# A change to a kernel

A Trainium2 kernel in raw Bass. Each change is traced through the code before it is run; then its result is given, and at the end why.

## The inputs

From the reference program:

~~~python
kernel_name = 'mk_adaln_ffn_d2_seqx_r4_87d449'
~~~

The reference program's inputs, by name, type and shape:

~~~text
x: float32 [64, 64, 1024]
cond_128: float32 [64, 128]
fside_S_0: float32 [64]
L0_cond_weight: float32 [64, 16, 9]
L0_cond_c_weight: float32 [64, 128]
L0_ffn_weight: float32 [1024, 1024]
L1_cond_W0: float32 [128, 128]
L1_cond_b0: float32 [128]
L1_cond_W1: float32 [128, 128]
L1_cond_b1: float32 [128]
L1_cond_W2: float32 [128, 8]
L1_cond_b2: float32 [8]
L1_cond_weight: float32 [8, 64, 64, 1]
L1_cond_bias_k: float32 [8, 64]
L1_ffn_W: float32 [1024, 1024]
L1_ffn_b: float32 [1024]
L1_ffn_A: float32 [1024, 32]
L1_ffn_Bmat: float32 [32, 1024]
L1_ffn_LiMEs: float32 [8, 32]
~~~

## The kernel

This version passes the check below. Parts that the changes do not touch are left out, as marked.

~~~python
from contextlib import ExitStack
import numpy as np
import concourse.bass as bass
from concourse import mybir
F32 = mybir.dt.float32
F16 = mybir.dt.float16
BF16 = mybir.dt.bfloat16
U32 = mybir.dt.uint32
I32 = mybir.dt.int32
ALU = mybir.AluOpType
ACT = mybir.ActivationFunctionType
AX = mybir.AxisListType
P = 128
B, CH, L = 64, 64, 1024
GRP, CG = 4, 16
TAPS = 9
PH = 8
MB = L // PH
MW = MB + 1
NT = B // 2
NL = L // P
HALF = L // 2
NK, HID = 8, 128
R, E = 32, 8
ZR = R + E
NTOK = B * CH
NANCH = NTOK // 2
NJ = NANCH // P
ZW = 64 + ZR
QMAX = 127.0
HALF_BIAS = 1536.0
MAGIC = 12582912.0 + 0x6600
# ... lines 33 to 40 left out
PACK = {}
PACK_W = 0
for _name, _n in (("condT", B), ("w_ctx", GRP * P), ("fside", GRP), ("mw0", HID), ("mw1", HID), ("mw2", NK), ("mb01", 2), ("mb2", NK),
                  ("w8", NL * E), ("a", NL * R), ("limes", R), ("mixb", CH), ("limes4", 4 * R)):
    PACK[_name] = slice(PACK_W, PACK_W + _n)
    PACK_W += _n
PACK_1 = PACK["w8"].start
def program(nc, x, x_phases, conv_taps, pack, w_nat, w_rows, w_q, mix_w, w_b, b_ffn, out):
    ctx = ExitStack()
    with ctx:
        ctx.enter_context(nc.allow_non_contiguous_dma(reason="small weights"))
        def sb(name, shape, dt):
            return ctx.enter_context(nc.sbuf_tensor(name, shape, dt))
        sems = {}
        def sem(name):
            if name not in sems:
                sems[name] = ctx.enter_context(nc.semaphore(name))
            return sems[name]
        def wait(eng, name, val):
            if val > 0:
                eng.wait_ge(sem(name), val)
        ffn_wT = sb("ffn_wT", [P, 2, NL, L], F16)
        wq_nat = ffn_wT[:, :, :, :].rearrange("p a c l -> p (a c l)").bitcast(F32)
# ... lines 64 to 70 stand in the diff
        mixT = sb("mixT", [P, NT, P], F32)
        mix_flat = mixT[:, :, :].rearrange("p a t -> p (a t)").bitcast(F16)
        zT = sb("zT", [P, NTOK], F32)
        agg = zT[:, 0:CH * 32].rearrange("b (i o) -> b i o", i=CH)
        x_in = sb("x_in", [P, 3, L], F32)
        x_ph = sb("x_ph", [P, 3, GRP * 2 * MW], F32)
        yb = sb("yb", [P, 2, 8, MB], F32)
        yv = sb("yv", [P, 8, MB], F32)
        yq_both = sb("yq_both", [P, 2, L], BF16)
        yq = yv[:, :, :].bitcast(F16).rearrange("p s (m w) -> p s m w", w=2)[:, :, :, 0]
        yqT = yq_both[:, :, :].rearrange("p a (s m) -> p a s m", s=PH)
        f_both = sb("f_both", [P, 2, L], F16)
        f16 = f_both[:, 0, :]
        abs_junk = f_both[:, 1, :].bitcast(BF16)
        x1 = sb("x1", [P, 2, L], F32)
        wst = sb("wst", [P, 2, L], F32)
        wsc_b = sb("wsc_b", [P, L], F32)
        bias_b = sb("bias_b", [P, L], F32)
        wsum_b = sb("wsum_b", [P, L], F32)
        row_bias = sb("row_bias", [P, L], F32)
        b_rank = row_bias[0:R, :]
        ident = sb("ident", [P, P], F32)
        identb = sb("identb", [P, P], BF16)
        identh = sb("identh", [P, P], F16)
        ones16 = sb("ones16", [P, 1], F16)
        ones_b = sb("ones_b", [P, P], BF16)
        conv_w = sb("conv_w", [P, GRP, 16 * CG], F32)
        pk = sb("pk", [P, PACK_W], F32)
        b_flat = sb("b_flat", [P, 256], F32)
        kw_flat = sb("kw_flat", [P, 256], F32)
        bias_flat = sb("bias_flat", [P, NL], F32)
        ybias = sb("ybias", [P, B, GRP], F32)
        agg_b = sb("agg_b", [B, CH], F32)
        mixb_row = sb("mixb_row", [NT, P], F32)
        row_ends = sb("row_ends", [NT, 3, P], F16)
        w_ends = sb("w_ends", [NL, 2, P], F16)
        b_ends = sb("b_ends", [P, 2, NL], F16)
        h0 = sb("h0", [HID, B], F32)
        h1 = sb("h1", [HID, B], F32)
# ... lines 110 to 117 stand in the diff
        wq_inv = sb("wq_inv", [P, NL], F32)
        z_w = sb("z_w", [P, NL, ZW], F16)
        z_col = sb("z_col", [P, 1], F32)
        scal = sb("scal", [P, 1], F32)
        s_max = sb("s_max", [P, 7], F32)
        s_top = sb("s_top", [7, 1], F32)
        s_exp = sb("s_exp", [P, 6], F32)
        s_up = sb("s_up", [P, 6], F32)
        s_down = sb("s_down", [P, 6], F32)
        w_part = sb("w_part", [P, NL], F32)
        w_sum = sb("w_sum", [P, NL], F32)
        w_max = sb("w_max", [P, 1], F32)
        w_top = sb("w_top", [1, 1], F32)
        w_exp = sb("w_exp", [P, 1], F32)
        w_up = sb("w_up", [P, 1], F32)
        w_down = sb("w_down", [P, 1], F32)
        rowmax = sb("rowmax", [P, 8], F32)
        chanmax = sb("chanmax", [8, CG], F32)
        chanmax_rep = sb("chanmax_rep", [8, PH, CG], F32)
        yscale = sb("yscale", [P, 8], F32)
        yinv = sb("yinv", [P, 8], F32)
        tok_junk = sb("tok_junk", [P, 8], F32)
# ... lines 140 to 148 left out
        b_parts = sb("b_parts", [3 * R + 5, L], F16)
# ... lines 150 to 157 left out
        pair_top = sb("pair_top", [P, PAIRS], F32)
        pair_inv = sb("pair_inv", [P, KEPT], F32)
        ratio = sb("ratio", [P, KEPT], F32)
        gsm = sb("gsm", [P, 6, NJ], F32)
        gmx = sb("gmx", [P, 8], F32)
        g_top = sb("g_top", [2, 1], F32)
        gate = yb[:, 0, :, :].rearrange("p n (j e) -> p n j e", e=E)
        top8 = yv[:, 0, :].rearrange("p (j e) -> p j e", e=E)
        gateT = wsc_b[:, 0:P]
        ps = ctx.enter_context(nc.psum_tensor("ps", [P, 8 * 512], F32))
        def bank(n, k=1):
            return ps[:, n * 512:(n + k) * 512]
        ps_conv, ps_mix, ps_tr, ps_small, ps_dense = bank(0, 2), bank(2, 2), bank(4), bank(5), bank(6, 2)
        ps_trh = ps_tr.bitcast(F16)
        ps_g = bank(2, 4)
        agg_dram = nc.dram_tensor("agg_scratch", [2, B, CH, 32], F32, kind="Internal").ap()
        ends_dram = nc.dram_tensor("ends_scratch", [3, NT, P], F16, kind="Internal").ap()
        rows_dram = nc.dram_tensor("rows_scratch", [4, L], F16, kind="Internal").ap()
        aggb_dram = nc.dram_tensor("aggb_scratch", [B * CH], F32, kind="Internal").ap()
        x1_dram = nc.dram_tensor("x1_scratch", [NT, P, L], F32, kind="Internal").ap()
        x2_dram = nc.dram_tensor("x2_scratch", [KEPT, P, L], F32, kind="Internal").ap()
        def acc_bank(t, h):
# ... lines 180 to 185 stand in the diff
            return bank(6 + h) if n % 2 == 0 else bank(h)
        def delta_bank(n, h):
            return bank(2 + 2 * (n % 2) + h)
        def pair_banks(j):
            return bank(6 + j % 2), bank(0), bank(7 - j % 2)
        def x2_slot(n):
            return (KEPT + n) % RING
        def xb(n):
            s = n % NXB
            if s == 0:
                return x_ph[:, 2, 0:L]
            if s < 4:
                return x_in[:, s - 1, :]
            return x1[:, s - 4, :] if s < 6 else wst[:, s - 6, :]
        stage_b = (row_bias[:, :], conv_w[:, :, :].rearrange("p g n -> p (g n)"))
        def t_stage(q, r):
            return wst[:, r, :] if q % 2 == 0 else stage_b[r]
        t_homes = (x_ph[:, :, :].rearrange("p s n -> p (s n)")[:, 0:2 * L].bitcast(F16), wqT_flat[:, NTOK:2 * NTOK],
                   mix_flat[:, 0:4 * L], mix_flat[:, 4 * L:8 * L])
        def t_home(q):
            return t_homes[q].rearrange("p (w r n) -> p w r n", w=2, r=2)
        def x_sum(i):
            return (bias_b, wsum_b)[i]
        s_homes = ((yq_both[:, :, :].rearrange("p a n -> p (a n)").bitcast(F16), f_both[:, :, :].rearrange("p a n -> p (a n)")),
                   (stage_b[1].bitcast(F16), wsc_b[:, :].bitcast(F16)))
        def s_home(j, i):
            return s_homes[j % 2][i].rearrange("p (s a n) -> p s a n", s=2, a=2)
        x_t = x.rearrange("(t b) c l -> t (b c) l", b=2)
        out_t = out.rearrange("(t b) c l -> t (b c) l", b=2)
        block = ctx.enter_context(nc.Block())
        @block.sync
        def _(sp):
            def load_wq(o):
                sp.dma_start(wq_nat[:, o * L:(o + 1) * L], w_q[o * P:(o + 1) * P, :]).then_inc(sem(f"wq_loaded{o}"), 16)
            def load_phases(t):
                wait(sp, "conv_ready", t - 2)
                sp.dma_start(x_ph[:, t % 3, :], x_phases[t]).then_inc(sem(f"ph_loaded{t % 3}"), 16)
            def load_x(t):
                wait(sp, "x1_ready", 2 * (t - 2))
                sp.dma_start(x_in[:, t % 3, :], x_t[t]).then_inc(sem(f"x_loaded{t % 3}"), 16)
            load_wq(0)
            sp.dma_start(pk[:, 0:PACK_1], pack[:, 0:PACK_1]).then_inc(sem("pack1_loaded"), 16)
            load_wq(1)
# ... lines 229 to 237 stand in the diff
            load_phases(1)
            load_wq(5)
            sp.dma_start(b_flat[:, :], w_b.rearrange("r (a l) -> (r a) l", a=4)).then_inc(sem("flat_loaded"), 16)
            sp.dma_start(kw_flat[:, :], mix_w.rearrange("k o i a -> (k o i a)").rearrange("(p n) -> p n", p=P)).then_inc(sem("flat_loaded"), 16)
            sp.dma_start(bias_flat[:, :], b_ffn.rearrange("(p n) -> p n", n=NL)).then_inc(sem("flat_loaded"), 16)
            load_wq(6)
            load_wq(7)
            load_x(0)
            load_phases(2)
            load_x(1)
            sp.dma_start(b_rank, w_b).then_inc(sem("b_loaded"), 16)
            load_phases(3)
            load_x(2)
            sp.wait_ge(sem("agg_ready"), 4)
            for h in range(2):
                sp.dma_start(agg_dram[h], agg[h * B:(h + 1) * B]).then_inc(sem("scratch_saved"), 16)
            sp.wait_ge(sem("scratch_saved"), 32)
            sp.wait_ge(sem("mixT_zeroed"), 2)
            for h in range(2):
                for e in range(2):
                    sp.dma_start(mixT[e * CH:(e + 1) * CH, :, e * CH + 32 * h:e * CH + 32 * h + 32],
                                 agg_dram[h].rearrange("(t e) i o -> e i t o", e=2)[e]).then_inc(sem("mixT_loaded"), 16)
            sp.wait_ge(sem("agg_b_ready"), 1)
            sp.dma_start(aggb_dram.rearrange("(b o) -> b o", o=CH), agg_b[:, :]).then_inc(sem("scratch_saved"), 16)
            sp.wait_ge(sem("scratch_saved"), 48)
            sp.dma_start(zT[64:ZW, :], aggb_dram.rearrange("(a n) -> a n", a=1).to_broadcast([ZR, NTOK])).then_inc(sem("agg_b_loaded"), 16)
# ... lines 264 to 318 left out
            for c in range(1, NT + 3):
# ... lines 320 to 333 left out
                if c == 2:
                    sp.dma_start(bias_b[:, :], b_ffn.rearrange("(a l) -> a l", a=1).to_broadcast([P, L])).then_inc(sem("bias_loaded"), 16)
# ... lines 336 to 352 left out
            fetch_x2(7)
            fetch_x1(6)
            fetch_x1(7)
            fetch_x2(8)
            fetch_x2(9)
            sp.wait_ge(sem("row_ends_ready"), 3)
            for i in range(3):
                sp.dma_start(ends_dram[i], row_ends[:, i, :]).then_inc(sem("scratch_saved"), 16)
            sp.wait_ge(sem("scratch_saved"), 128)
            for row, i in ((0, 0), (1, 0), (2, 1), (3, 2), (4, 2)):
                sp.dma_start(z_parts[3 * R + row:3 * R + row + 1, :], ends_dram[i:i + 1].rearrange("a t p -> a (t p)")).then_inc(sem("z_rows_loaded"), 16)
            for n in range(8, NT, 2):
                if n + 2 < NT:
                    fetch_x2(n + 2)
                    fetch_x2(n + 3)
                fetch_x1(n)
                fetch_x1(n + 1)
        @block.tensor
        def _(pe):
            mm, tr = nc.tensor.matmul, nc.tensor.transpose
            def wq_transposed(o):
                pe.wait_ge(sem("wq_rounded"), o + 1)
# ... lines 375 to 380 stand in the diff
                last.then_inc(sem("wqT_psum"), 1)
            def wq_scales_out(h):
                pe.wait_ge(sem("wq_rounded"), 4 * h + 4)
# ... lines 384 to 402 stand in the diff
                wait(pe, f"ph_loaded{t % 3}", 16 * (t // 3 + 1))
                wait(pe, "yb_ready", t)
                xp = x_ph[:, t % 3, :].rearrange("p (g b m) -> p g b m", g=GRP, b=2)
                lo, hi = slice(0, P // 2), slice(P // 2, P)
                here, there = slice(0, MB), slice(1, MW)
                def part(g, o, k, w, view, first=False, last=False):
                    return mm(ps_conv[o, g * 2 * MB:(g + 1) * 2 * MB], conv_w[k, g, w.start + o.start:w.start + o.stop], xp[k, g, :, view],
                              start=first, stop=last, skip_group_check=True)
                for g in range(GRP):
                    if g == 2 and t > 3:
                        wait(pe, "f_ready", 2 * t - 4)
                    part(g, lo, slice(0, P), slice(P, 2 * P), here, first=g % 2 == 0)
                    part(g, hi, slice(0, P), slice(0, P), there, first=g % 2 == 0)
                for g in range(2):
                    part(g, lo, hi, slice(0, P), there, last=g == 1)
                    part(g + 2, lo, lo, slice(0, P), there, last=g == 1)
                    part(g, hi, lo, slice(P, 2 * P), here, last=g == 1)
                    last = part(g + 2, hi, hi, slice(P, 2 * P), here, last=g == 1)
                last.then_inc(sem("conv_ready"), 1)
            def z_done(c):
                return max(2 * (c // 2) - 4, 0)
            def row_total(t):
# ... lines 425 to 428 left out
                mm(ps_small[:, 140:141], ones_b[:, :], top, start=True, stop=True).then_inc(sem("total_psum"), 1)
            def tokens_out(t):
                wait(pe, "yv_ready", t + 1)
                wait(pe, "yqT_ready", t)
                if t == 0:
                    pe.wait_ge(sem("agg_ready"), 4)
                for s in range(8):
                    last = tr(ps_trh[:, s * P:(s + 1) * P], yq[:, s, :], identh[:, :])
                last.then_inc(sem("yqT_psum"), 1)
            def mix(t):
# ... lines 439 to 442 left out
                for k in range(NL):
                    for j in range(2):
                        for e in range(2):
                            b, l = slice(e * CH, (e + 1) * CH), k * P + j * 64
                            last = mm(bank(2 + e)[j * 64:(j + 1) * 64, k * CH:(k + 1) * CH], x1[b, t % 2, l:l + 64], mixT[b, t, b],
                                      start=True, stop=True)
                last.then_inc(sem("mix_ready"), 2)
            def int_product(t, h, lo=0, hi=PH):
                if lo == 0:
                    wait(pe, "yqT_ready", t + 1)
                    wait(pe, "f_ready", 2 * t - 1 + h)
                    if t == 0:
                        pe.wait_ge(sem("wqT_ready"), 4 * h + 4)
# ... lines 456 to 460 left out
                for p in range(lo, hi):
                    last = mm(acc_bank(t, h), yqT[:, t % 2, p, :], wqT[:, p, h * HALF:(h + 1) * HALF], start=p == 0, stop=p == PH - 1)
                if hi == PH:
                    last.then_inc(sem("acc_ready"), 1)
            def max_rows(t):
                wait(pe, "rowmax_ready", t + 1)
                wait(pe, "bound_ready", 2 * (t - 3) + 1)
                tr(ps_small[0:8, 0:P], rowmax[:, :], ident[:, :]).then_inc(sem("rowmaxT_ready"), 1)
            def max_back(t):
                wait(pe, "chanmax_ready", t + 1)
                tr(ps_small[:, 128:136], chanmax_rep[:, :, :].rearrange("p a c -> p (a c)"), ident[0:8, 0:8]).then_inc(sem("max_psum"), 1)
            def z_bias_sums():
                pe.wait_ge(sem("z_w_ready"), 1)
                for n, c in ((0, 0), (1, 64)):
                    for k in range(NL):
                        last = mm(bank(7)[64:ZW, 0:1], z_w[:, k, c:c + ZR], ones16[:, 0:1],
                                  start=n == 0 and k == 0, stop=n == 1 and k == NL - 1)
                last.then_inc(sem("z_col_psum"), 1)
            def rank_pair(t):
# ... lines 480 to 487 left out
                for k in range(NL):
                    mm(rank[0:ZW, 0:2 * P], z_w[:, k, :], x2_cols[:, s:s + 2, 0, k, :], start=k == 0, stop=False, skip_group_check=True)
                for k in range(NL):
                    o = 64 * (k % 2)
                    last = mm(rank[o:o + ZR, 0:2 * P], z_w[:, k, 0:ZR], x2_cols[:, s:s + 2, 1, k, :],
                              start=False, stop=k >= NL - 2, skip_group_check=True)
                last.then_inc(sem("z_psum"), 1)
            anchors = zT.rearrange("p (j a e) -> p j a e", a=P, e=2)
            def logits_out(j):
                wait(pe, "z_ready", 2 * j + 2)
                if j == 0:
                    pe.wait_ge(sem("gate_w_ready"), 1)
                    pe.wait_ge(sem("limesT_ready"), 1)
                o = 256 + j * 2 * E
                return mm(ps_small[:, o:o + 2 * E], anchors[0:ZR, j, :, 1], gate_w[:, :], start=True, stop=True)
            def dense(n, h, lo=0, hi=NL):
# ... lines 504 to 513 left out
                    wait(pe, "folded", 2 * n - 3 + h)
                o = dense_bank(n, h)
                for k in range(lo, hi):
                    for i, (a, w) in enumerate(((0, 0), (0, 1), (1, 0))):
                        last = mm(o, x2_cols[:, x2_slot(n), a, k, :], ffn_wT[:, w, k, h * HALF:(h + 1) * HALF],
                                  start=k == 0 and i == 0, stop=k == NL - 1 and i == 2)
                if hi == NL:
                    last.then_inc(sem("dense_ready"), 1)
            def warm(n):
                for _ in range(n):
                    mm(bank(3)[:, 0:P], identb[:, :], identb[:, :], start=True, stop=True)
            pe.wait_ge(sem("ident_ready"), 2)
            warm(24)
            pe.wait_ge(sem("pack1_loaded"), 16)
            for g in range(GRP):
                last = mm(ps_small[:, 128 + g * B:128 + (g + 1) * B], pk[:, PACK["w_ctx"]][:, g * P:(g + 1) * P],
                          pk[:, PACK["condT"]], start=True, stop=True)
            last.then_inc(sem("ctx_psum"), 1)
            mm(bank(2)[:, 0:B], pk[:, PACK["mw0"]], pk[:, PACK["condT"]], start=True, stop=True).then_inc(sem("mlp_psum"), 1)
            warm(4)
            pe.wait_ge(sem("h_act"), 1)
            mm(bank(2)[:, 64:64 + B], pk[:, PACK["mw1"]], h0[:, :], start=True, stop=True).then_inc(sem("mlp_psum"), 1)
# ... lines 536 to 558 stand in the diff
            tokens_out(0)
            wq_scales_out(0)
            max_back(1)
            wq_transposed(5)
            wq_transposed(6)
            int_product(0, 0)
            wq_transposed(7)
            wq_scales_out(1)
            pe.wait_ge(sem("s_max_ready"), 7)
            pe.wait_ge(sem("yinv_ready"), 2)
            tr(ps_small[0:7, 160:288], s_max[:, :], ident[:, :]).then_inc(sem("s_top_psum"), 1)
            conv(2)
            pe.wait_ge(sem("s_top_ready"), 1)
            mm(ps_small[:, 300:307], s_top[:, 0:1].to_broadcast([7, P]), ident[0:7, 0:7], start=True, stop=True).then_inc(sem("s_top_psum"), 1)
            int_product(0, 1)
            tokens_out(1)
            pe.wait_ge(sem("s_scale_ready"), 1)
            max_rows(2)
            max_back(2)
            logits_at = {c: [] for c in range(W_BOUND + 2, NT)}
            j = 0
            for c in logits_at:
# ... lines 581 to 583 left out
            for c in range(3, NT):
                conv(c)
                mix(c - 3)
                if c == W_BOUND + 1:
                    wait(pe, "yinv_ready", c)
                    pe.wait_ge(sem("w_top_ready"), 1)
                    mm(ps_small[:, 300:301], w_top[:, 0:1].to_broadcast([1, P]), ident[0:1, 0:1], start=True, stop=True).then_inc(sem("w_top_psum"), 1)
# ... lines 591 to 606 left out
                if c == W_BOUND:
                    pe.wait_ge(sem("w_max_ready"), 1)
                    wait(pe, "yinv_ready", c + 1)
                    tr(ps_small[0:1, 160:288], w_max[:, :], ident[:, :]).then_inc(sem("w_top_psum"), 1)
# ... lines 611 to 614 left out
                if c == W_TURN:
                    pe.wait_ge(sem("w_sum_ready"), NL)
                    tr(rank_bank(0)[0:NL, 256:256 + P], w_sum[:, :], ident[:, :]).then_inc(sem("w_top_psum"), 1)
# ... lines 618 to 645 left out
            tr(ps_small[0:2, 0:P], gmx[:, 0:2], ident[:, :]).then_inc(sem("g_top_psum"), 1)
            dense(2, 0, 3, 6)
            pe.wait_ge(sem("g_top_ready"), 1)
            mm(ps_small[:, 128:130], g_top[:, 0:1].to_broadcast([2, P]), ident[0:2, 0:2], start=True, stop=True).then_inc(sem("g_top_psum"), 1)
# ... lines 650 to 653 left out
            tr(ps_g[:, 0:P], gate[:, 7, :, :].rearrange("p j e -> p (j e)"), ident[:, :]).then_inc(sem("gateT_psum"), 1)
            dense(3, 0, 3, 8)
            pe.wait_ge(sem("gateT_ready"), 1)
            for i in range(4):
                for k in range(4):
                    q = slice(k * 32, (k + 1) * 32)
                    last = mm(bank(2 + k)[0:R, i * P:(i + 1) * P], limes_n[q, i, :], gateT[q, :], start=True, stop=True)
            last.then_inc(sem("pmix_psum"), 1)
# ... lines 662 to 664 left out
            tr(ps_small[0:NT, 0:R], z_max[:, :], ident[0:R, 0:R]).then_inc(sem("z_top_psum"), 1)
            dense(4, 1, 0, 4)
            pe.wait_ge(sem("z_top_ready"), 1)
            for i in range(2):
                last = mm(ps_small[:, 128 + i * NT:128 + (i + 1) * NT], z_col4[:, i:i + 1].to_broadcast([NT, P]), ident[0:NT, 0:NT], start=True, stop=True)
            last.then_inc(sem("z_top_psum"), 1)
            dense(4, 1, 4, 8)
            def delta(n):
# ... lines 673 to 679 left out
                for h in range(2):
                    last = mm(delta_bank(n, h), z_parts[:, t * P:(t + 1) * P], b_parts[:, h * HALF:(h + 1) * HALF], start=True, stop=True)
                last.then_inc(sem("delta_ready"), 1)
# ... lines 683 to 690 left out
            def product(b, left, right, fresh):
                for k in range(4):
                    for i, (a, w) in enumerate(((0, 0), (0, 1), (1, 0))):
                        last = mm(b, left(a, k), right(w, k), start=fresh and k == 0 and i == 0, stop=k == 3 and i == 2, skip_group_check=True)
                last.then_inc(sem("prod_ready"), 1)
# ... lines 696 to 726 left out
                product(sum_c, x2_part(n1, 1), w_part_of(1, 0), True)
                for n in deltas[5]:
                    delta(n)
                pe.wait_ge(sem("pair_folded"), 7 * j + 5)
                product(sum_a, x2_part(n2, 1), t_part(1, 0), False)
            dense(5, 0)
            dense(5, 1)
            pair(0, ((0, 1), (2,), (3,), (4,), (5,), ()))
            for j in range(1, PAIRS - 1):
                pair(j, ((2 * j + 4,), (2 * j + 5,), (), (), (), ()))
            pair(PAIRS - 1, ((), (NT - 4,), (), (NT - 3,), (NT - 2,), (NT - 1,)))
        @block.scalar
        def _(act):
            A = nc.scalar.activation
            def wq_out(o):
                act.wait_ge(sem("wqT_psum"), o + 1)
                A(wqT[:, :, o * P:(o + 1) * P], bank(6 + o % 2).bitcast(F16).rearrange("p (e c) -> p e c", e=PH),
                  ACT.Copy, bias=-HALF_BIAS).then_inc(sem("wqT_ready"), 1)
            def wsc_out(h):
                act.wait_ge(sem("wsc_psum"), h + 1)
                A(wsc_b[:, h * HALF:(h + 1) * HALF], bank(2 + h), ACT.Copy).then_inc(sem("wsc_ready"), 1)
# ... lines 748 to 754 stand in the diff
                wait(act, "x1sum_ready", t)
                wait(act, "w_abs_ready", min(t + 3 - W_ABS, NL))
                wait(act, "w_sum_ready", min(t + 3 - W_SUMS, NL))
                A(abs_junk[:, :], x1[:, t % 2, :], ACT.Abs, accum_out=x1sum[:, t % 2:t % 2 + 1]).then_inc(sem("x1sum_ready"), 1)
            def tokens_sb(t):
                wait(act, "yqT_psum", t + 1)
                wait(act, "acc_ready", 2 * (t - 1))
                A(yqT[:, t % 2, :, :].rearrange("m p (s c) -> m s p c", s=8),
                  ps_trh.rearrange("m (s p c) -> m s p c", s=8, p=PH), ACT.Copy, bias=-HALF_BIAS).then_inc(sem("yqT_ready"), 1)
            def high(t, h):
                wait(act, "mix_ready", 2 * t + 1 + h)
                if h == 0:
                    wait(act, "t_ready", 2 * t + 2)
                    if t >= RING:
                        act.wait_ge(sem("z_psum"), (t - RING) // 2 + 1)
                        act.wait_ge(sem(f"x2_moved{t % RING}"), 16 * (t // RING))
                A(x2_cols[:, t % RING, 0, :, h * CH:(h + 1) * CH], bank(2 + h).rearrange("p (c t) -> p c t", c=NL),
                  ACT.Copy, scale=t_up[:, t % 4:t % 4 + 1]).then_inc(sem("hi_ready"), 1)
            def scale_rows(t):
                wait(act, "yinv_ready", t + 1)
                wait(act, "yqT_psum", t)
                for s in range(8):
                    last = A(yv[:, s, :], yb[:, t % 2, s, :], ACT.Copy, scale=yinv[:, s:s + 1], bias=MAGIC)
                last.then_inc(sem("yv_ready"), 1)
            def w_abs(k):
                act.wait_ge(sem(f"w_loaded{k % 2}"), 16 * (k // 2 + 1))
                act.wait_ge(sem("x1sum_ready"), k + W_ABS - 2)
                A(abs_junk[:, :], wst[:, k % 2, :], ACT.Abs, accum_out=w_part[:, k:k + 1]).then_inc(sem("w_abs_ready"), 1)
            def w_sums(k):
                act.wait_ge(sem("ws_loaded"), 16 * (k + 1))
                act.wait_ge(sem("x1sum_ready"), k + W_SUMS - 2)
                A(abs_junk[:, :], row_bias[:, :], ACT.Copy, accum_out=w_sum[:, k:k + 1]).then_inc(sem("w_sum_ready"), 1)
            def w_high(k):
                act.wait_ge(sem("w_scale_ready"), 2)
                act.wait_ge(sem(f"w_loaded{k % 2}"), 16 * ((NL + k) // 2 + 1))
                A(ffn_wT[:, 0, k, :], wst[:, k % 2, :], ACT.Copy, scale=w_up[:, 0:1]).then_inc(sem("w_hi_ready"), 1)
            def t_scale(q, rs=(0, 1)):
                act.wait_ge(sem(f"t_loaded{q % 2}"), 32 * (q // 2 + 1))
                for r in rs:
                    A(t_stage(q, r), t_stage(q, r), ACT.Copy, scale=w_up[:, 0:1]).then_inc(sem("t_scaled"), 1)
            def t_high(q):
# ... lines 796 to 802 left out
                for r in range(2):
                    A(t_home(q)[:, 0, r, :], t_stage(q, r), ACT.Copy).then_inc(sem("t_hi_ready"), 1)
            def normalized(n):
# ... lines 806 to 809 left out
                A(cols, cols, ACT.Copy, scale=ratio[:, t:t + 1]).then_inc(sem("norm_ready"), 1)
            def s_high(j):
                wait(act, "prod_ready", 7 * (j - 2) + 5 if j >= 2 else 0)
                if j == 0:
                    act.wait_ge(sem("acc_ready"), 2 * NT)
                    act.wait_ge(sem("x1_ready"), 2 * NT)
                if j == 1:
                    act.wait_ge(sem("t_lo_ready"), 8)
                    act.wait_ge(sem("pmix_psum"), 1)
                for i in (1, 0):
                    act.wait_ge(sem("s_sum_ready"), 6 * j + (4 if i else 6))
                    A(s_home(j, i)[:, :, 0, :], x_sum(i)[:, :].rearrange("p (s n) -> p s n", s=2), ACT.Copy).then_inc(sem("s_hi_ready"), 1)
            def z_bias(k):
                if k == 0:
                    act.wait_ge(sem("agg_b_loaded"), 32)
                    act.wait_ge(sem("z_col_ready"), 1)
                cols = zT[64:ZW, k * 1024:(k + 1) * 1024]
                A(cols, cols, ACT.Copy, scale=z_col[64:ZW, :]).then_inc(sem("z_bias_ready"), 1)
            mb01 = pk[:, PACK["mb01"]]
            act.wait_ge(sem("mlp_psum"), 1)
            A(h0[:, :], bank(2)[:, 0:B], ACT.Gelu, bias=mb01[:, 0:1]).then_inc(sem("h_act"), 1)
            act.wait_ge(sem("mlp_psum"), 2)
            A(h1[:, :], bank(2)[:, 64:64 + B], ACT.Gelu, bias=mb01[:, 1:2]).then_inc(sem("h_act"), 1)
            act.wait_ge(sem("att_logits_ready"), 2)
# ... lines 834 to 852 stand in the diff
            wsc_out(0)
            wq_out(5)
            wq_out(6)
            scale_rows(1)
            wq_out(7)
            wsc_out(1)
            tokens_sb(1)
            scale_rows(2)
            act.wait_ge(sem("s_scale_ready"), 2)
            act.wait_ge(sem("z_w_zeroed"), 1)
            A(z_w[:, :, 0:R], pk[:, PACK["a"]].rearrange("p (k r) -> p k r", k=NL), ACT.Copy, scale=s_up[:, 1:2]).then_inc(sem("rank_hi_ready"), 1)
            A(z_w[:, :, R:ZR], pk[:, PACK["w8"]].rearrange("p (k r) -> p k r", k=NL), ACT.Copy, scale=s_up[:, 0:1]).then_inc(sem("rank_hi_ready"), 1)
            for c in range(3, NT):
                row_sums(c - 3)
                if 0 <= c - W_ABS < NL:
                    w_abs(c - W_ABS)
                if 0 <= c - W_SPLIT < NL:
                    w_high(c - W_SPLIT)
                if 0 <= c - W_SUMS < NL:
                    w_sums(c - W_SUMS)
                if 0 <= c - W_SUMS - NL < 2:
                    t_scale(0, (c - W_SUMS - NL,))
                high(c - 3, 0)
                high(c - 3, 1)
                if c == 4:
                    act.wait_ge(sem("z_col_psum"), 1)
                    A(z_col[64:ZW, :], bank(7)[64:ZW, 0:1], ACT.Copy).then_inc(sem("z_col_ready"), 1)
                if 4 <= c < 8:
                    z_bias(c - 4)
                if c == 8:
                    act.wait_ge(sem("b_loaded"), 16)
                    for n in (0, 2):
                        A(b_parts[n * R:(n + 1) * R, :], b_rank, ACT.Copy, scale=s_up[0:R, 3:4]).then_inc(sem("rank_hi_ready"), 1)
# ... lines 886 to 904 left out
            A(gate[:, 3], gate[:, 2], ACT.Exp).then_inc(sem("gate_exp_ready"), 1)
            act.wait_ge(sem("gate_in_ready"), 2)
            A(gate[:, 5], gate[:, 5], ACT.Exp, scale=-2.0).then_inc(sem("gate_exp_ready"), 1)
# ... lines 908 to 910 left out
            A(gateT, bank(2)[:, 0:P], ACT.Copy).then_inc(sem("gateT_ready"), 1)
            t_high(3)
            def z_high(i, k):
                act.wait_ge(sem("z_scaled"), i + 1)
                for n in range(2):
                    A(z_parts[n * R:(n + 1) * R, k * 1024:(k + 1) * 1024], zT[0:R, k * 1024:(k + 1) * 1024], ACT.Copy).then_inc(sem("z_high"), 1)
            def store(n, cols=slice(0, L), parts=7):
# ... lines 918 to 949 left out
            store(NT - 1, slice(HALF, L), 5)
# ... lines 951 to 955 left out
        def _(pool):
            g = nc.gpsimd
            g.memset(ident[:, :], 0.0).then_inc(sem("ident_zero"), 1)
# ... lines 959 to 961 left out
            for m in (ident, identb, identh):
# ... lines 963 to 989 left out
            def t_sums(q):
                pool.wait_ge(sem("t_scaled"), 2 * q + 2)
                r0, r1 = t_stage(q, 0), t_stage(q, 1)
                lo, hi = slice(0, HALF), slice(HALF, L)
# ... lines 994 to 1010 left out
            def s_sums(j):
                pool.wait_ge(sem("s_sum_ready"), 6 * j + 2)
                a, b = x_sum(0), x_sum(1)
                lo, hi = slice(0, HALF), slice(HALF, L)
# ... lines 1015 to 1035 left out
            t_low(1)
            t_low(2)
            pool.wait_ge(sem("gate_ready"), 1)
            t_sums(3)
            x_sums(0)
            t_low(3)
            s_sums(0)
            s_low(0)
            for j in range(1, PAIRS):
                x_sums(j)
                s_sums(j)
                s_low(j)
        @block.vector
        def _(dve):
            v = nc.vector
            chain = [0]
            def link(ins):
                chain[0] += 1
                ins.then_inc(sem("vector_chain"), 1)
                dve.wait_ge(sem("vector_chain"), chain[0])
            dve.wait_ge(sem("ident_ready"), 2)
# ... lines 1057 to 1063 stand in the diff
                v.tensor_reduce(wq_max[:, o:o + 1], wq_nat[:, o * L:(o + 1) * L], AX.X, ALU.max, apply_absolute_value=True).then_inc(sem("wq_max_ready"), 1)
            def wq_scales(o):
                dve.wait_ge(sem("wq_max_ready"), o + 1)
                v.tensor_scalar(wq_scale[:, o:o + 1], wq_max[:, o:o + 1], 1.0 / QMAX, 1e-30, ALU.mult, ALU.max).then_inc(sem("wq_scale_ready"), 1)
            def wq_inverse(o):
                dve.wait_ge(sem("wq_scale_ready"), o + 1)
                v.reciprocal(wq_inv[:, o:o + 1], wq_scale[:, o:o + 1]).then_inc(sem("wq_inv_ready"), 1)
            def wq_round(o):
                dve.wait_ge(sem("wq_inv_ready"), o + 1)
                s = wq_nat[:, o * L:(o + 1) * L]
                v.tensor_scalar(s, s, wq_inv[:, o:o + 1], MAGIC, ALU.mult, ALU.add).then_inc(sem("wq_rounded"), 1)
            def channel_bias():
                dve.wait_ge(sem("ctx_psum"), 1)
                link(v.tensor_tensor(ybias[:, :, :].rearrange("p b g -> p g b"), ps_small[:, 128:128 + GRP * B].rearrange("p (g b) -> p g b", g=GRP),
                                pk[:, PACK["fside"]].unsqueeze(2).to_broadcast([P, GRP, B]), ALU.add))
            def attention_logits():
                dve.wait_ge(sem("mlp_psum"), 3)
                v.tensor_tensor(att[:, :], bank(2)[0:B, 128:128 + NK], pk[0:B, PACK["mb2"]], ALU.add).then_inc(sem("att_logits_ready"), 1)
                dve.wait_ge(sem("att_logits_ready"), 1)
                v.tensor_reduce(att_s[:, 0:1], att[:, :], AX.X, ALU.max, negate=True).then_inc(sem("att_logits_ready"), 1)
            def attention():
# ... lines 1085 to 1091 stand in the diff
                dve.wait_ge(sem("flat_loaded"), 48)
                dve.wait_ge(sem("agg_b_ready"), 1)
                for n, src in enumerate((pk[:, PACK["w8"]], pk[:, PACK["a"]], pk[0:E, PACK["limes"]], b_flat[:, :], bias_flat[:, :],
                                         agg_b[:, :], kw_flat[:, :])):
                    v.tensor_reduce(s_max[0:{2: E, 5: B}.get(n, P), n:n + 1], src, AX.X, ALU.max, apply_absolute_value=True).then_inc(sem("s_max_ready"), 1)
            def small_scales():
                dve.wait_ge(sem("s_top_psum"), 2)
                link(v.tensor_scalar(scal[:, 0:1], ps_small[:, 306:307], 1.0, None, ALU.mult))
                link(v.tensor_scalar(s_exp[:, :], ps_small[:, 300:306], 1e-20, None, ALU.max))
                link(v.tensor_scalar(s_exp[:, :].bitcast(U32), s_exp[:, :].bitcast(U32), EXPMASK, None, ALU.bitwise_and))
                v.tensor_scalar(s_up[:, :].bitcast(I32), s_exp[:, :].bitcast(I32), -1.0, float((254 + TOP) << 23), ALU.mult, ALU.add).then_inc(sem("s_scale_ready"), 1)
                v.tensor_scalar(s_down[:, :].bitcast(I32), s_exp[:, :].bitcast(I32), float(-(TOP << 23)), None, ALU.add).then_inc(sem("s_scale_ready"), 1)
                dve.wait_ge(sem("s_scale_ready"), 2)
            def rank_weights():
                dve.wait_ge(sem("rank_hi_ready"), 2)
                v.scalar_tensor_tensor(z_w[:, :, 64:64 + R], pk[:, PACK["a"]].rearrange("p (k r) -> p k r", k=NL), s_up[:, 1:2],
                                       z_w[:, :, 0:R], ALU.mult, ALU.subtract)
                v.scalar_tensor_tensor(z_w[:, :, 64 + R:64 + ZR], pk[:, PACK["w8"]].rearrange("p (k r) -> p k r", k=NL), s_up[:, 0:1],
                                       z_w[:, :, R:ZR], ALU.mult, ALU.subtract).then_inc(sem("z_w_ready"), 1)
            def delta_weights():
                dve.wait_ge(sem("rank_hi_ready"), 4)
                v.scalar_tensor_tensor(b_parts[R:2 * R, :], b_rank, s_up[0:R, 3:4], b_parts[0:R, :], ALU.mult, ALU.subtract).then_inc(sem("b_parts_ready"), 1)
                v.tensor_scalar(limes_n[:, :, :].rearrange("p i r -> p (i r)"), pk[:, PACK["limes4"]], s_up[:, 2:3], 2.0 ** -(TOP + 1), ALU.mult, ALU.mult).then_inc(sem("b_parts_ready"), 1)
            def conv_bias(t):
                wait(dve, "conv_ready", t + 1)
                wait(dve, "yv_ready", t - 1)
                v.tensor_tensor(yb[:, t % 2, :, :].rearrange("p (b g) m -> p b g m", b=2), ps_conv.rearrange("p (g b m) -> p b g m", g=GRP, b=2),
                                ybias[:, 2 * t:2 * t + 2, :].unsqueeze(3).to_broadcast([P, 2, GRP, MB]), ALU.add).then_inc(sem("yb_ready"), 1)
# ... lines 1120 to 1123 left out
            def chan_max(t):
# ... lines 1125 to 1127 left out
                v.tensor_tensor(chanmax_rep[:, :, :], ps_small[0:8, 0:P].rearrange("p (a c) -> p a c", a=PH),
                                chanmax[:, :].unsqueeze(1).to_broadcast([8, PH, CG]), ALU.max).then_inc(sem("chanmax_ready"), 1)
# ... lines 1130 to 1155 left out
            def low(t, h):
                wait(dve, "hi_ready", 2 * t + h + 1)
                cols = slice(h * CH, (h + 1) * CH)
                v.scalar_tensor_tensor(x2_cols[:, t % RING, 1, :, cols], bank(2 + h).rearrange("p (k t) -> p k t", k=NL),
# ... lines 1160 to 1176 left out
            def pair_scales():
                each = t_down[:, 0:KEPT].rearrange("p (j e) -> p j e", e=2)
                link(v.tensor_tensor(pair_top[:, :], each[:, :, 0], each[:, :, 1], ALU.max))
                link(v.tensor_scalar(pair_down[:, :].rearrange("p (j e) -> p j e", e=2), pair_top[:, :].unsqueeze(2).to_broadcast([P, PAIRS, 2]),
# ... lines 1181 to 1309 left out
            link(v.tensor_tensor(h_log, h_log, bias_b[:, 0:E].unsqueeze(1).to_broadcast([P, NJ, E]), ALU.add))
# ... lines 1311 to 1323 left out
            v.tensor_tensor(lg, lg, gsm[:, 0, :].unsqueeze(2).to_broadcast([P, NJ, E]), ALU.subtract).then_inc(sem("gate_in_ready"), 1)
# ... lines 1325 to 1327 left out
            link(v.tensor_tensor(pr, ex, gsm[:, 2, :].unsqueeze(2).to_broadcast([P, NJ, E]), ALU.mult))
            for j in range(NJ):
                last = v.max(top8[:, j, :], pr[:, j, :])
            link(last)
            v.tensor_tensor(mk, pr, top8[:, :, 1:2].to_broadcast([P, NJ, E]), ALU.subtract).then_inc(sem("gate_in_ready"), 1)
# ... lines 1333 to 1339 left out
            v.tensor_tensor(gt, wt, gsm[:, 5, :].unsqueeze(2).to_broadcast([P, NJ, E]), ALU.mult).then_inc(sem("gate_ready"), 1)
# ... lines 1341 to 1343 left out
            def z_mixed(i, k):
                dve.wait_ge(sem("pmix_psum"), 1)
                zk = zT[0:R, k * 1024:(k + 1) * 1024].rearrange("p (a e) -> p a e", e=2)
                link(v.tensor_tensor(zk, zk, ps_g[0:R, k * 512:(k + 1) * 512].unsqueeze(2).to_broadcast([R, 512, 2]), ALU.mult))
# ... lines 1348 to 1366 left out
            def ends():
                dve.wait_ge(sem("agg_b_loaded"), 32)
                v.tensor_scalar(row_ends[:, 0, :], mixb_row[:, :], z_col4[:, 3:4], None, ALU.mult).then_inc(sem("row_ends_ready"), 1)
                v.tensor_scalar(row_ends[:, 2, :], z_col4[:, 2:3].to_broadcast([NT, P]), s_down[0:NT, 4:5], None, ALU.mult).then_inc(sem("row_ends_ready"), 1)
                dve.wait_ge(sem("row_ends_ready"), 2)
                v.scalar_tensor_tensor(row_ends[:, 1, :], mixb_row[:, :], z_col4[:, 3:4], row_ends[:, 0, :], ALU.mult, ALU.subtract).then_inc(sem("row_ends_ready"), 1)
            def z_scale(k):
                zk = zT[0:R, k * 1024:(k + 1) * 1024].rearrange("p (t c) -> p t c", c=P)
                v.tensor_tensor(zk, zk, z_up[0:R, 8 * k:8 * k + 8].unsqueeze(2).to_broadcast([R, 8, P]), ALU.mult).then_inc(sem("z_scaled"), 1)
# ... lines 1376 to 1449 left out
def kernel(**inputs):
# ... lines 1451 to 1470 left out
    rows = dict(
# ... lines 1472 to 1476 left out
        mb2=_np.broadcast_to(f["L1_cond_b2"], (B, NK)),
# ... lines 1478 to 1483 left out
    laid = dict(x=f["x"], x_phases=phases.reshape(NT, P, GRP * 2 * MW), conv_taps=taps.reshape(P, GRP, 16 * CG), pack=pack,
                w_nat=f["L1_ffn_W"], w_rows=f["L1_ffn_W"].T, w_q=f["L0_ffn_weight"], mix_w=f["L1_cond_weight"], w_b=f["L1_ffn_Bmat"], b_ffn=f["L1_ffn_b"])
# ... lines 1486 to 1491 left out
    args.append(nc.dram_tensor("out", (B, CH, L), F32, kind="ExternalOutput").ap())
# ... lines 1493 to 1495 left out
~~~

## The check

Each version is built for the chip and then run in the instruction-level simulator with its race detector on. The run must end, and the outputs must be finite and agree with the reference within bounds. A version can fail by a data race, a semaphore race, a deadlock, NaN or inf, wrong values, a read of memory that it has not written, or a refusal by the build. The simulator fills memory that was never written with NaN and refuses most reads of bytes that still belong to an earlier tile. The race detector takes semaphore waits and drains, with what follows from them, as order. Queue order serves between TensorE's matmuls and transposes, except in the row-tile case below; on another engine it does not order a compute instruction's write after an earlier compute instruction's read, whatever the distance. It also counts as data races, when nothing orders them, two engines on one PSUM bank and 32-partition quadrant, reads included; two matmuls from different row tiles of one tiling mode into one bank and quadrant; and two Pool instructions in which different Q7 cores both read or both write the same 16 partitions, the cores being counted from each operand's start partition. A wait on an engine's compute instruction covers its earlier compute instructions. Most reads of SBUF or PSUM bytes last written under another tensor's name are refused, padding included.

## Change 1, to the kernel above

~~~diff
--- before.py
+++ after.py
@@ -64,7 +64,7 @@
         ring = sb("ring", [P, RING, L], F32)
         ring_flat = ring[:, :, :].rearrange("p s l -> p (s l)")
         x2_cols = ring_flat.bitcast(F16).rearrange("p (s h c t) -> p s h c t", s=RING, h=2, c=NL)
-        kw = [ring_flat[32 * g:32 * g + NK, 2 * L:4 * L] for g in range(2)]
+        kw = [ring_flat[32 * g:32 * g + NK, 2 * L:3 * L] for g in range(4)]
         wqT = sb("wqT", [P, PH, L], BF16)
         wqT_flat = wqT[:, :, :].rearrange("p a l -> p (a l)").bitcast(F16)
         z_parts = wqT_flat[0:3 * R + 5, 0:NTOK]
@@ -110,8 +110,8 @@
         att = sb("att", [B, NK], F32)
         att_e = sb("att_e", [B, NK], F32)
         att_s = sb("att_s", [B, 4], F32)
-        att2 = sb("att2", [B, 2, 32], F32)
-        attT = sb("attT", [2 * 32, B], F32)
+        att4 = sb("att4", [B, 4, 32], F32)
+        attT = sb("attT", [4 * 32, B], F32)
         set_mask = sb("set_mask", [P, 8], F32)
         wq_max = sb("wq_max", [P, NL], F32)
         wq_scale = sb("wq_scale", [P, NL], F32)
@@ -180,6 +180,8 @@
             if t == 0:
                 return bank(2 + h)
             return bank(6) if h == 0 and t < NT - 2 else bank(h)
+        def agg_bank(g):
+            return bank((6, 7, 3, 4)[g])
         def rank_bank(t):
             return bank(7) if t < NT - 4 else ps_tr
         def dense_bank(n, h):
@@ -229,9 +231,9 @@
             load_phases(0)
             sp.dma_start(conv_w[:, :, :], conv_taps).then_inc(sem("conv_w_loaded"), 16)
             load_wq(2)
-            for g in range(2):
-                sp.dma_start(kw[g].rearrange("k (q n) -> k q n", q=4),
-                             mix_w.rearrange("k (q g o) i a -> g k q (o i a)", q=4, g=2)[g]).then_inc(sem("kw_loaded"), 16)
+            for g in range(4):
+                sp.dma_start(kw[g].rearrange("k (h n) -> k h n", h=2),
+                             mix_w.rearrange("k (h g o) i a -> g k h (o i a)", h=2, g=4)[g]).then_inc(sem("kw_loaded"), 16)
             load_wq(3)
             sp.dma_start(pk[:, PACK_1:PACK_W], pack[:, PACK_1:PACK_W]).then_inc(sem("pack2_loaded"), 16)
             load_wq(4)
@@ -375,6 +377,8 @@
                 if o == 0:
                     pe.wait_ge(sem("ident_ready"), 3)
                 wait(pe, "wqT_ready", o - 1)
+                if o == 2:
+                    pe.wait_ge(sem("agg_ready"), 2)
                 q = wq_nat[:, o * L:(o + 1) * L].bitcast(F16).rearrange("p (m e w) -> p e m w", e=PH, w=2)
                 for e in range(PH):
                     last = tr(bank(6 + o % 2).bitcast(F16)[:, e * P:(e + 1) * P], q[:, e, :, 0], identh[:, :])
@@ -384,19 +388,17 @@
                 pe.wait_ge(sem("agg_ready"), 4)
                 if h == 0:
                     pe.wait_ge(sem("agg_b_ready"), 1)
+                    pe.wait_ge(sem("limesT_ready"), 1)
                 for o in range(4 * h, 4 * h + 4):
                     last = mm(ps_mix[:, o * P:(o + 1) * P], wq_scale[:, o:o + 1].to_broadcast([P, P]), ident[:, :], start=True, stop=True)
                 last.then_inc(sem("wsc_psum"), 1)
-            def agg_weights(jj):
-                if jj:
-                    pe.wait_ge(sem("agg_ready"), 2)
-                else:
-                    pe.wait_ge(sem("attT_ready"), 1)
-                    pe.wait_ge(sem("kw_loaded"), 32)
+            def agg_weights():
+                pe.wait_ge(sem("attT_ready"), 1)
+                pe.wait_ge(sem("kw_loaded"), 64)
+                pe.wait_ge(sem("wqT_ready"), 2)
                 for h in range(2):
-                    for g in range(2):
-                        q = 2 * h + jj
-                        last = mm(bank(3 + g)[h * B:(h + 1) * B, :], attT[32 * g:32 * g + NK, :], kw[g][:, q * 512:(q + 1) * 512], start=True, stop=True)
+                    for g in range(4):
+                        last = mm(agg_bank(g)[h * B:(h + 1) * B, :], attT[32 * g:32 * g + NK, :], kw[g][:, h * 512:(h + 1) * 512], start=True, stop=True)
                         if h:
                             last.then_inc(sem("agg_psum"), 1)
             def conv(t):
@@ -536,23 +538,22 @@
             warm(4)
             pe.wait_ge(sem("h_act"), 2)
             mm(bank(2)[0:B, 128:128 + NK], h1[:, :], pk[:, PACK["mw2"]], start=True, stop=True).then_inc(sem("mlp_psum"), 1)
-            warm(16)
+            warm(8)
             pe.wait_ge(sem("conv_w_loaded"), 16)
             conv(0)
             wq_transposed(0)
             pe.wait_ge(sem("att_ready"), 1)
-            tr(bank(2)[0:64, 192:192 + B], att2[:, :, :].rearrange("b g k -> b (g k)"), ident[0:B, 0:B]).then_inc(sem("mlp_psum"), 1)
+            tr(bank(2)[:, 192:192 + B], att4[:, :, :].rearrange("b g k -> b (g k)"), ident[0:B, 0:B]).then_inc(sem("mlp_psum"), 1)
             wq_transposed(1)
             warm(16)
             max_rows(0)
             conv(1)
             max_back(0)
-            agg_weights(0)
+            agg_weights()
             wq_transposed(2)
             pe.wait_ge(sem("pack2_loaded"), 16)
             mm(bank(2)[0:B, 256:256 + CH], attT[0:NK, :], pk[0:NK, PACK["mixb"]], start=True, stop=True).then_inc(sem("mlp_psum"), 1)
             tr(bank(2)[0:R, 384:384 + E], pk[0:E, PACK["limes"]], ident[0:E, 0:E]).then_inc(sem("mlp_psum"), 1)
-            agg_weights(1)
             wq_transposed(3)
             wq_transposed(4)
             max_rows(1)
@@ -748,7 +749,7 @@
             def agg_out(j):
                 act.wait_ge(sem("agg_psum"), j + 1)
                 A(agg[:, :, 8 * j:8 * j + 8].rearrange("b i o -> b o i"),
-                  bank(3 + j % 2).rearrange("b (o i) -> b o i", o=8), ACT.Copy).then_inc(sem("agg_ready"), 1)
+                  agg_bank(j).rearrange("b (o i) -> b o i", o=8), ACT.Copy).then_inc(sem("agg_ready"), 1)
             def row_sums(t):
                 wait(act, "x1_ready", 2 * t + 2)
                 wait(act, "total_psum", t - 1)
@@ -834,19 +835,19 @@
             A(att_e[:, :], att[:, :], ACT.Exp, bias=att_s[:, 0:1]).then_inc(sem("att_exp_ready"), 1)
             wq_out(0)
             act.wait_ge(sem("mlp_psum"), 4)
-            A(attT[:, :], bank(2)[0:64, 192:192 + B], ACT.Copy).then_inc(sem("attT_ready"), 1)
+            A(attT[:, :], bank(2)[:, 192:192 + B], ACT.Copy).then_inc(sem("attT_ready"), 1)
             wq_out(1)
             agg_out(0)
             agg_out(1)
             scale_rows(0)
             wq_out(2)
+            agg_out(2)
+            agg_out(3)
             act.wait_ge(sem("mlp_psum"), 5)
             act.wait_ge(sem("mlp_psum"), 6)
             A(agg_b[:, :], bank(2)[0:B, 256:256 + CH], ACT.Copy).then_inc(sem("agg_b_ready"), 1)
             act.wait_ge(sem("gate_w_zeroed"), 1)
             A(gate_w[0:R, E:2 * E], bank(2)[0:R, 384:384 + E], ACT.Copy).then_inc(sem("limesT_ready"), 1)
-            agg_out(2)
-            agg_out(3)
             wq_out(3)
             wq_out(4)
             tokens_sb(0)
@@ -1057,7 +1058,7 @@
             v.memset(gate_w[:, :], 0.0).then_inc(sem("gate_w_zeroed"), 1)
             dve.wait_ge(sem("gate_w_zeroed"), 1)
             v.tensor_copy(gate_w[R:ZR, 0:E], ident[R:ZR, R:ZR]).then_inc(sem("gate_w_ready"), 1)
-            link(v.memset(att2[:, :, :], 0.0))
+            link(v.memset(att4[:, :, :], 0.0))
             link(v.tensor_reduce(set_mask[:, :], ident[:, :].rearrange("p (s c) -> p s c", c=CG), AX.X, ALU.add))
             def wq_maxima(o):
                 dve.wait_ge(sem(f"wq_loaded{o}"), 16)
@@ -1085,7 +1086,7 @@
                 dve.wait_ge(sem("att_exp_ready"), 1)
                 link(v.tensor_reduce(att_s[:, 1:2], att_e[:, :], AX.X, ALU.add))
                 link(v.reciprocal(att_s[:, 2:3], att_s[:, 1:2]))
-                v.tensor_scalar(att2[:, :, 0:NK], att_e[:, :].unsqueeze(1).to_broadcast([B, 2, NK]), att_s[:, 2:3], None, ALU.mult).then_inc(sem("att_ready"), 1)
+                v.tensor_scalar(att4[:, :, 0:NK], att_e[:, :].unsqueeze(1).to_broadcast([B, 4, NK]), att_s[:, 2:3], None, ALU.mult).then_inc(sem("att_ready"), 1)
             def small_maxima():
                 link(v.memset(s_max[:, :], 0.0))
                 dve.wait_ge(sem("pack2_loaded"), 16)
~~~

### Trace

1. The hunks, in order.
- `kw`: four views of ring slot 2, at partitions 0, 32, 64 and 96, each 8 by 1024.
- `att2` becomes `att4` [64, 4, 32]; `attT` grows to 128 partitions.
- `agg_bank(g)` gives banks 6, 7, 3, 4.
- SP: four `kw` DMAs instead of two, total 64.
- `wq_transposed(2)` gains a wait on `agg_ready` 2; `wq_scales_out(0)` gains `limesT_ready` 1.
- `agg_weights` becomes one call of eight matmuls, waiting on `attT_ready`, `kw_loaded` 64 and `wqT_ready` 2.
- PE main: `warm(8)`, a 128-partition transpose, the second `agg_weights` call gone.
- ACT: `agg_out` banks, the `attT` copy, `agg_out(2)` and `agg_out(3)` moved ahead of `agg_b`.
- DVE: memset and scaling of `att4`.

2. Does each `kw[g]` hold the right data? `kw_flat` has 128 * 256 = 32768 elements, so each of 8 k holds 4096, which is 64 o by 64 i with a = 1. The pattern `k (h g o) i a`, h=2 and g=4, leaves o = 8, with index 32h + 8g + o. A run is 8 * 64 = 512, and `kw[g]` splits 1024 into 2 by 512. Before, the index was 16q + 8g + o with q = 2h + jj, or 32h + 16jj + 8g + o. So new g stands for old 2*jj + g. `agg_out(j)` writes columns 8j to 8j+7: j=0 takes o 0..7, j=2 takes 16..23, j=3 takes 24..31, with h on the partition halves. The mapping is the same, and all 1024 columns read are written by the DMAs.

3. Is attention replicated where the matmul reads it? `att4` is zeroed whole through `link`, then columns 0..7 of each 32 are written from a [64,4,8] broadcast. The flattened [64,128] transposes to `bank(2)[:, 192:256]`, 128 by 64, with `ident[0:B, 0:B]` matching 64 input partitions. The ACT copy covers 128 by 64, all of it written. `attT[32 * g:32 * g + NK, :]` for g=3 is partitions 96..103, holding weights k 0..7. Values agree.

4. Does the wider bank 2 write meet another engine in quadrants 2 and 3? Their last readers are the Gelu ACTs over 128 partitions, and PE has passed `h_act` 2. DVE's logits read precedes `att_ready`, which PE awaits. The next PE write to bank 2 is the mixb matmul, after `agg_weights` waited for `attT_ready` 1. Ordered on both sides.

5. Are the matmuls legal? K=8 at partitions 0, 32, 64, 96 gives row tiles 0, 32, 64, 96, and outputs start at 0 or 64. The Trainium skill's TensorE page permits those four starts for the row tile and takes the column tile from the output start. N = 512 fp32 fills one bank. Both operands share a start partition. The printed `limes_n[q, i, :]` product also works at start 96, though with a 32-wide output.

6. Do row tiles collide? Bank 6 receives only row tile 0, bank 7 only 32, bank 3 only 64, bank 4 only 96, for h=0 and h=1 alike. Earlier writers are `wq_transposed(0)` and `(1)` in 6 and 7 and `warm` in 3, all K=128, another tiling mode. In bank 2, the mixb matmul (K=8 from 0) and the limes transpose (K=8 from 0) share a row tile. No conflict arises.

7. Can agg writes hit ACT reads of banks 6 and 7? `wq_out(0)` reads bank 6 and `wq_out(1)` bank 7, incrementing `wqT_ready` to 1 and 2. PE waits `wqT_ready` 2 first. Afterwards `wq_transposed(2)` writes bank 6 and `(3)` bank 7; the wait `agg_ready` 2 covers `agg_out(0)` on bank 6 and `agg_out(1)` on bank 7. `(4)` reuses bank 6 after `wqT_ready` 3, from `wq_out(2)`. Closed for both banks.

8. Who next touches banks 3 and 4? No `warm` follows `agg_weights` in the printed start-up. `tokens_out(0)` writes bank 4 after `agg_ready` 4, i.e. after `agg_out(3)`. `wq_scales_out(1)` writes bank 3 under the same wait.

9. Moving `agg_out` ahead of the `agg_b` and `gate_w` copies breaks an implication: `agg_ready` 4 no longer proves bank 2 was read. `wq_scales_out(0)` writes columns 0..511 of bank 2. It waits `agg_b_ready` 1 and now `limesT_ready` 1, so both reads are finished. SP waits `agg_b_ready` separately before storing `agg_b`, and `small_maxima` does too. `logits_out` has its own `limesT_ready` wait.

10. Can `agg_out(j)` read too early? `agg_psum` rises only at h=1, in order g=0..3; the wait j+1 names the h=1 matmul of bank g=j. The TensorE page says matmuls complete in program order, so h=0 is covered. Later h=1 matmuls use other banks.

11. Deadlock hunt. PE emits transposes 0, attention, 1, `max_rows(0)`, `conv(1)`, `max_back(0)`, then needs `wqT_ready` 2. ACT supplies this from `wqT_psum` 1, `mlp_psum` 4, `wqT_psum` 2, all earlier on PE. ACT then runs `agg_out(0)` and `(1)`, letting `wq_transposed(2)` go; `scale_rows(0)` depends on `max_back(0)`, already issued, and `wq_out(2)` on `wqT_psum` 3. `agg_out(2)` and `(3)` need `agg_psum` 3 and 4, present. Then `mlp_psum` 5 and 6 come after transpose 2. The `limesT_ready` wait sits after `tokens_out(0)`; ACT reaches that copy before `wq_out(3)`, and `gate_w_zeroed` is early DVE work. `kw_loaded` 64 equals four times 16, with no wait between those SP issues. No cycle in the printed lines.

12. Is ring slot 2 reused safely? `high(2, 0)` writes it after `mix_ready`, raised by PE matmuls later than the `kw` reads. All views belong to the name `ring`. Slot 3 loses a start-up write; its printed first user, `high(3, h)`, writes before reading.

13. Space: `att4` adds 256 bytes per partition; `attT` keeps its 256. RING is among the left-out lines, so the total cannot be formed. `warm(8)` changes time only.

14. Nothing found fails. The riskiest new access is `agg_weights` writing banks 6 and 7 between weight transposes, closed by `wqT_ready` 2 before it and `agg_ready` 2 after it. The reordered bank 2 reads are closed by `limesT_ready` 1. The forecast is a pass, with small doubt left over the unseen space total and hidden lines.

Verdict before the run: it passes the check (chance of passing: 90 in 100).

### Result

The version passed the check. It also gave the right result on a Trainium2 chip.

## Why change 1 passed

A near version failed with a data race:

~~~text
PsumBankConflict: PSUM bank conflict (core 0): PE WRITE(ps) and the earlier Activation READ(ps) both use PSUM bank 2, partitions 0-31, and nothing orders them: the earlier instruction is Activation instruction #21 and engine PE is only synchronized with Activation instructions through #20.
Prior Instruction I-5796 : ACT Activation wait:S[gate_w_zeroed]>=1 out=[dt.float32@gate_w_set+8:[[16, 32], [1, 8]]] in=[dt.float32@ps_set+1408:[[4096, 32], [1, 8]], 0, 1, 0] func=ActivationFunctionType.Copy  update:S[limesT_ready]++1
[cut]
~~~

From that version to this one:

~~~diff
--- before.py
+++ after.py
@@ -389,4 +389,5 @@
                 if h == 0:
                     pe.wait_ge(sem("agg_b_ready"), 1)
+                    pe.wait_ge(sem("limesT_ready"), 1)
                 for o in range(4 * h, 4 * h + 4):
                     last = mm(ps_mix[:, o * P:(o + 1) * P], wq_scale[:, o:o + 1].to_broadcast([P, P]), ident[:, :], start=True, stop=True)
~~~

The easiest place to break is bank 2. `wq_scales_out(0)` writes `ps_mix[:, o * P:(o + 1) * P]` for o = 0..3, which is all of bank 2. ACT still has two copies to read from that bank: `agg_b` from columns 256..319 and `gate_w` from columns 384..391.

Before the change, `agg_out(2)` and `agg_out(3)` came after both copies, so the wait on `agg_ready` 4 covered them. The change moves both calls ahead of the copies. `agg_ready` 4 then proves neither read, and `agg_b_ready` 1 proves only the first. The added `pe.wait_ge(sem("limesT_ready"), 1)` orders the second.

The near version lacks exactly that line. Its message names a PE write and Activation instruction #21, the read that updates `limesT_ready`, in bank 2, partitions 0-31, with PE synchronized only through #20. The message does not name the PE instruction; it is likely the first matmul of `wq_scales_out(0)`.

The rule is in the check's text, the message and the PSUM page: two engines on one bank and quadrant need an order, even for disjoint columns. The page measured such pairs raising `PSUM_COLLISION` on trn2. The near version on a chip: not run.

Banks 6 and 7 are held by `wqT_ready` 2 before the aggregation matmuls and `agg_ready` 2 before `wq_transposed(2)`.

The trace in hindsight. The forecast was right. Step 9 decided it: it saw that moving `agg_out` "breaks an implication" and closed the bank 2 reads with `agg_b_ready` 1 and `limesT_ready` 1, the very wait that the near version lacks. Step 7 closed the reuse of banks 6 and 7. Step 13 left the space total open because RING is not printed, and step 12 took slots 2 and 3 for t = 2 and 3, which also rests on RING, and knew only printed users of them. The passing build and simulator run settle both doubts for this check, and the chip run gave the right result.

To carry over. When instructions whose semaphore another engine waits on are moved ahead of reads of a PSUM bank, list every read that the old wait covered by order and check that each is still covered by some wait before the bank's next writer, even where the columns differ.
